# A change to a kernel

A Trainium2 kernel in raw Bass. Each change is traced through the code before it is run; then its result is given, and at the end why.

## The inputs

The reference program's inputs, by name, type and shape:

~~~text
x: float32 [32, 128, 256]
ctx_1024: float32 [32, 128, 256]
L0_attn_Wq: float32 [256, 256]
L0_attn_bq: float32 [256]
L0_attn_Wk: float32 [256, 256]
L0_attn_bk: float32 [256]
L0_attn_Wv: float32 [256, 256]
L0_attn_bv: float32 [256]
L0_attn_Wo: float32 [256, 256]
L0_attn_bo: float32 [256]
L0_xattn_Wk: float32 [256, 256]
L0_xattn_Wv: float32 [256, 256]
L0_xattn_bv: float32 [256]
L0_xattn_Wq: float32 [256, 256]
L0_xattn_bq: float32 [256]
L0_xattn_Wo: float32 [256, 256]
L0_xattn_bo: float32 [256]
L0_ffn_norm1_w: float32 [256]
L0_ffn_norm2_w: float32 [256]
L0_ffn_wq: float32 [256, 256]
L0_ffn_wk: float32 [256, 256]
L0_ffn_wv: float32 [256, 256]
L0_ffn_wo: float32 [256, 256]
L0_ffn_router_w: float32 [256, 8]
L0_ffn_sh_gate: float32 [256, 512]
L0_ffn_sh_up: float32 [256, 512]
L0_ffn_sh_down: float32 [512, 256]
L0_ffn_e_gate: float32 [8, 256, 512]
L0_ffn_e_up: float32 [8, 256, 512]
L0_ffn_e_down: float32 [8, 512, 256]
~~~

## The kernel

This version passes the check below. Parts that the changes do not touch are left out, as marked.

~~~python
from contextlib import ExitStack
import concourse.bass as bass
from concourse import mybir
F32 = mybir.dt.float32
F32R = mybir.dt.float32r
I32 = mybir.dt.int32
BF16 = mybir.dt.bfloat16
ALU = mybir.AluOpType
ACT = mybir.ActivationFunctionType
AX = mybir.AxisListType
P = 128
B, S, D = 32, 128, 256
H, DH = 16, 16
DK = D // P
PAIRS = B // 2
# ... lines 16 to 24 left out
UT = TOK
FH = FT // 2
SHARED = B * S // UT
BEFORE = 8
FULL = 2 * B * S // UT - 1
HALF = E + 1
TILES = FULL + HALF
UNITS = SHARED + TILES
ROWS = FULL * UT + HALF * P
ROW = D + 2
SLOTS = ROWS // P
PICKS = 2 * B
CHUNK = 16
PIECE = 4
LATE_SUMS = 9
SENT_BEHIND = 4
SECOND_FROM = 2
KINDS = ("w_gate", "w_up", "w_down")
# ... lines 43 to 49 stand in the diff
        ("qx", 3), ("o1_1", 2), ("to1_0", 2), ("sx", 3), ("tm_0", 4), ("s3_1", 4), ("to1_1", 2), ("turn_h2", 6),
        ("turn_px", 3), ("v3", 4), ("pvx", 3), ("logits", 6), ("s3t_0", 4), ("qk1_0", 0), ("tm_1", 4), ("out1", 2),
        ("s3t_1", 4), ("qk1_1", 0), ("s1_0", 1), ("s1_1", 1), ("pv3_0", 4), ("out3", 5), ("turn_lg", 6),
        ("turn_h", 3), ("pv3_1", 4), ("v1", 0),],
    "act": [
        ("o1hi_1", 3), ("h2e", 7), ("pxe", 4), ("o3_hi", 6), ("v3e", 5), ("ctx_hi", 3), ("lgc", 7), ("exp3_00", 5),
        ("exp3_01", 5), ("exp3_02", 5), ("exp3_03", 5), ("exp3_10", 5), ("exp3_11", 5), ("sq_h", 4), ("exp3_12", 5),
        ("exp3_13", 5), ("norm_h", 4), ("exp1_0", 2), ("h_hi", 4), ("pvc_0", 5), ("exp1_1", 2), ("pvc_1", 5),
        ("t1e_0", 2), ("x1_hi", 3), ("q3_0e", 4), ("t1e_1", 2), ("q3_1e", 4), ("k3_0e", 4), ("k3_1e", 4),
        ("x_hi", 0), ("sq_h2", 6), ("qxe", 3), ("norm_h2", 6), ("o1hi_0", 2), ("expx", 3),],
    "dve": [
        ("max3_0", 5), ("o1e_1", 3), ("o1lo_0", 3), ("maxx", 4), ("qs_0", 5), ("max3_1", 5), ("recx", 4),
        ("o1lo_1", 3), ("z2", 4), ("bn2", 4), ("qs_1", 5), ("qk1_0e", 1), ("y1", 3), ("bn1", 3), ("qk1_1e", 1),
        ("o3_lo", 6), ("max1_0", 2), ("sub1_0", 2), ("max1_1", 2), ("sub1_1", 2), ("x3", 6), ("lge", 7),
        ("den1_0", 2), ("h_lo", 4), ("e3_0", 5), ("r3_0", 5), ("v1e", 1), ("e3_1", 5), ("x1_lo", 3), ("r3_1", 5),
        ("den1_1", 2), ("o1e_0", 2), ("voe", 3),],
    "pool": [
        ("norm_x2", 5), ("root1", 4), ("root_h", 5), ("norm_x1", 4), ("x_lo", 1), ("root_h2", 7), ("o3e_0", 6),
# ... lines 68 to 101 left out
def bank_users():
    last, found = {}, {}
    for it in range(PAIRS + MAX_LAG):
        for job, lag in SCHEDULE["pe"]:
            if 0 <= it - lag < PAIRS:
                found[job, it - lag] = sorted({last[b] for b in BANK[job] if b in last})
                last.update((b, (job, it - lag)) for b in BANK[job])
    return found
def in_order(engine):
    return [(job, it - lag) for it in range(PAIRS + MAX_LAG) for job, lag in SCHEDULE[engine] if 0 <= it - lag < PAIRS]
# ... lines 112 to 116 left out
def phase_a(nc, t, scratch, sem, kept):
    ctx = ExitStack()
    def sb(name, shape, dt=F32):
        return ctx.enter_context(nc.sbuf_tensor(name, shape, dt))
    with ctx:
# ... lines 122 to 177 left out
        x2_x3, h2_in = (kept["late"][:, 2 * D * i:2 * D * (i + 1)].rearrange("p (b d) -> p b d", b=2) for i in range(2))
        h2_t = kept["late"][:, 4 * D:6 * D].rearrange("p (d n) -> p d n", d=DK)
        stats = {n: sb(f"stats_{n}", [P, 2, 6]) for n in ("y1", "z2")}
        mean_var = {n: sb(f"mean_var_{n}", [P, 2, 2]) for n in ("y1", "z2")}
        var_eps = {n: sb(f"var_eps_{n}", [P, 2]) for n in ("y1", "z2", "h", "h2")}
        rstd = {n: sb(f"rstd_{n}", [P, 2]) for n in ("y1", "z2", "h", "h2")}
# ... lines 184 to 190 left out
        factor = {n: p3t[:, i // 2, 4 * (i % 2):4 * (i % 2) + 4, :].rearrange("p h n -> p (h n)").rearrange("p (d n) -> p d n", d=DK)
                  for i, n in enumerate(("xq", "xk", "xv", "xo"))}
# ... lines 193 to 196 left out
        counters = {family: sem(f"{family[0]}_done") for family in sorted(set(FAMILY.values())) if family[0] not in RINGS}
        done = {job: counters[FAMILY[job]] for job in JOBS if job not in RINGS}
        loaded = {job: [sem(f"{job}_{i}") for i in range(BUFS[b])] for job, b in RINGS.items()}
        const_loaded, factor_loaded = sem("const_loaded"), sem("factor_loaded")
        first_loaded, second_loaded, rest_loaded = sem("first_loaded"), sem("second_loaded"), sem("rest_loaded")
        raw_hi_done, raw_lo_done = sem("raw_hi_done"), sem("raw_lo_done")
        factors_ready, product_hi_done, product_done = (sem(n) for n in ("factors_ready", "product_hi_done", "product_done"))
        zeros_set = sem("zeros_set")
        eps_done, half_step_done = sem("eps_done"), sem("half_step_done")
# ... lines 206 to 228 left out
        with nc.Block() as block:
            @block.sync
            def _(sp):
# ... lines 232 to 241 left out
                def step(job, pair):
# ... lines 243 to 256 left out
                    elif job == "store_q1":
                        after(sp, "qk1_0e", pair)
                        after(sp, "qk1_1e", pair)
                        for i, n in enumerate(("q1", "k1")):
# ... lines 261 to 293 left out
                def load_kept():
                    for last in ("qk1_0", "qk1_1", "v1"):
                        after(sp, last, PAIRS - 1)
                    for k, n in enumerate(KINDS):
# ... lines 298 to 301 left out
                for it in range(PAIRS + MAX_LAG):
                    if it == PAIRS + 3:
                        load_kept()
                    for job, lag in SCHEDULE["sp"]:
                        if 0 <= it - lag < PAIRS:
# ... lines 307 to 500 left out
            def _(act):
# ... lines 502 to 506 left out
                def split_products():
                    act.wait_ge(factors_ready, 1)
                    for i, (n, scale) in enumerate((("wqx", D ** -0.5), ("wvo", 1.0))):
# ... lines 510 to 515 left out
                def step(job, pair):
# ... lines 517 to 572 left out
                    elif job in ("norm_h", "norm_h2"):
# ... lines 574 to 576 left out
                        for a in range(2):
                            ins = act.activation(dst[:, a, :], src[:, a, :], ACT.Copy, scale=rstd[name][:, a:a + 1])
# ... lines 579 to 663 left out
            def _(dve):
                def low(i):
                    n = split_order[i]
                    dve.wait_ge(raw_hi_done, i + 1)
                    dve.scalar_tensor_tensor(out=w_lo[n][:, :, :], in0=raw[n], scalar=scales.get(n, 1.0),
                                             in1=w_hi[n][:, :, :].bitcast(F32), op0=ALU.mult, op1=ALU.subtract).then_inc(raw_lo_done, 1)
                def low_products():
# ... lines 671 to 673 left out
                    for i, (n, scale) in enumerate((("wqx", D ** -0.5), ("wvo", 1.0))):
                        dve.wait_ge(product_hi_done, i + 1)
                        dve.scalar_tensor_tensor(out=w_lo[n][:, :, :], in0=psum[:, 512 * i:512 * (i + 1)].rearrange("p (d n) -> p d n", d=DK),
                                                 scalar=scale, in1=w_hi[n][:, :, :].bitcast(F32), op0=ALU.mult, op1=ALU.subtract)\
# ... lines 678 to 691 left out
                def moments(job, name, src, ready, user, pair):
                    after(dve, ready, pair)
                    free(dve, user, pair)
                    for a in range(2):
                        ins = dve.bn_stats(stats[name][:, a, :], src[:, a, :])
                    half_step(ins)
                    for a in range(2):
                        ins = dve.bn_aggr(mean_var[name][:, a, :], stats[name][:, a, :])
                    ins.then_inc(done[job], 1)
                def step(job, pair):
# ... lines 702 to 729 left out
                    elif job in ("o1e_0", "o1e_1"):
# ... lines 731 to 734 left out
                        dve.tensor_tensor(p1[:, a, :].rearrange("p (c d) -> p c d", d=DH),
                                          bank[f"o1_{a}"].rearrange("p (c d) -> p c d", d=DH),
                                          rden1[:, a, :].unsqueeze(2).to_broadcast([P, 32, DH]), ALU.mult).then_inc(done[job], 1)
# ... lines 738 to 767 left out
                    elif job == "z2":
                        after(dve, "pvx", pair)
                        after(dve, "recx", pair)
                        for a in range(2):
                            rows = x1[:, pair % BUFS["x1"], a, :]
                            ins = dve.scalar_tensor_tensor(out=rows, in0=bank["pvx"][:, a * D:(a + 1) * D],
                                                           scalar=rden_x[:, a:a + 1], in1=rows,
                                                           op0=ALU.mult, op1=ALU.add)
# ... lines 776 to 778 left out
                    elif job == "h_lo":
                        after(dve, "h_hi", pair)
                        for dk in range(DK):
                            ins = dve.scalar_tensor_tensor(out=parts["h"][1][:, dk, :], in0=bank["turn_h"][:, dk * TOK:(dk + 1) * TOK],
                                                           scalar=norm1[:, dk:dk + 1], in1=parts["h"][0][:, dk, :].bitcast(F32),
                                                           op0=ALU.mult, op1=ALU.subtract)
# ... lines 785 to 798 left out
                    elif job in ("qs_0", "qs_1"):
# ... lines 800 to 803 left out
                        for half in range(2):
                            ins = dve.scalar_tensor_tensor(out=qs[:, a, half:NG:2, :],
                                                           in0=bank[f"tm_{a}"][:, 0:DK * S].rearrange("p (c n) -> p c n", c=DK),
                                                           scalar=head_mask[:, 1 - half:2 - half],
                                                           in1=q3[:, half:NG:2, a * S:(a + 1) * S], op0=ALU.mult, op1=ALU.add)
                        ins.then_inc(done[job], 1)
                    elif job in ("e3_0", "e3_1"):
                        a = int(job[3])
                        after(dve, f"pvc_{a}", pair)
                        dve.scalar_tensor_tensor(out=rden3[:, a, :], in0=bank[f"pv3_{a}"][:, DK * S:2 * DK * S],
                                                 scalar=head_mask[:, 0:1], in1=rden3[:, a, :], op0=ALU.mult, op1=ALU.add)\
# ... lines 815 to 845 left out
            def _(pool):
                roots = [0]
                def root(job, name, src, scale, eps, ready, user, pair):
# ... lines 849 to 851 left out
                    pool.tensor_scalar(var_eps[name][:, :], src, scale, eps, ALU.mult, ALU.add).then_inc(eps_done, 1)
                    pool.wait_ge(eps_done, roots[0])
                    pool.tensor_tensor(rstd[name][:, :], var_eps[name][:, :], half_power[:, :], ALU.pow).then_inc(done[job], 1)
                def normalize(job, name, src, dst, ready, pair):
                    after(pool, ready, pair)
                    for a in range(2):
                        ins = pool.tensor_scalar(dst[:, a, :], src[:, a, :], mean_var[name][:, a, 0:1], rstd[name][:, a:a + 1],
                                                 ALU.subtract, ALU.mult)
                    ins.then_inc(done[job], 1)
                def step(job, pair):
# ... lines 862 to 875 left out
                    elif job == "root1":
                        root(job, "y1", mean_var["y1"][:, :, 1], 1.0, 1e-5, "bn1", "norm_x1", pair)
                    elif job == "root2":
                        root(job, "z2", mean_var["z2"][:, :, 1], 1.0, 1e-5, "bn2", "norm_x2", pair)
# ... lines 880 to 883 left out
                    elif job == "norm_x1":
                        free(pool, "turn_x1", pair, BUFS["x1"])
                        free(pool, "norm_x2", pair, BUFS["x1"])
                        normalize(job, "y1", x_res[:, pair % BUFS["x_res"], :, :], x1[:, pair % BUFS["x1"], :, :], "root1", pair)
                    elif job == "norm_x2":
                        for user in ("x3", "sum", "norm_h"):
                            free(pool, user, pair, BUFS["x2"])
                        normalize(job, "z2", x1[:, pair % BUFS["x1"], :, :], x2[:, pair % BUFS["x2"], :, :], "root2", pair)
                    elif job in ("o3e_0", "o3e_1"):
# ... lines 893 to 899 left out
                        pool.tensor_tensor(rows, rows, rden3[:, a, :].rearrange("p (g n) -> p g n", g=DK), ALU.mult).then_inc(done[job], 1)
# ... lines 901 to 911 left out
    def all_stored(engine):
        for job in ("store_sum", "store_h2", "store_h2t"):
            after(engine, job, PAIRS - 1)
# ... lines 915 to 919 left out
def phase_b(nc, t, scratch, sem, kept, all_stored, out):
    ctx = ExitStack()
    def sb(name, shape, dt=F32):
        return ctx.enter_context(nc.sbuf_tensor(name, shape, dt))
    with ctx:
        WC = DK * DFF
# ... lines 926 to 932 left out
        acc = sb("acc", [P, B, D])
# ... lines 934 to 949 left out
        y_rows = kept["late"][:, :].rearrange("p (i j d) -> p i j d", i=3, j=2)
# ... lines 951 to 969 left out
        late = spent[:, WC + 4 * ROW:3 * WC]
        more_than = late[:, 0:E * SHARED].rearrange("p (e j) -> p e j", e=E)
        past = late[:, E * SHARED:E * SHARED + TILES * E].rearrange("p (i e) -> p i e", e=E)
# ... lines 973 to 990 left out
        which = sb("which", [P, SLOTS, 2])
# ... lines 992 to 995 left out
        stats = sb("stats_b", [P, B, 6])
        mean_var = sb("mean_var_b", [P, B, 2])
        var_eps = sb("var_eps_b", [P, B])
        rstd = sb("rstd_b", [P, B])
        half_power = sb("half_power_b", [P, B])
        neg_mean = sb("neg_mean", [P, B])
        shift = sb("shift", [P, B])
        gate = [ctx.enter_context(nc.psum_tensor(f"gate{i}", [P, FH * UT], F32)) for i in range(2)]
        up = [ctx.enter_context(nc.psum_tensor(f"up{i}", [P, FH * UT], F32)) for i in range(2)]
        down = [ctx.enter_context(nc.psum_tensor(f"down{i}", [P, 2 * D], F32)) for i in range(2)]
        turned = [ctx.enter_context(nc.psum_tensor(f"turned{i}", [P, DK * UT], F32)) for i in range(2)]
        loaded = sem("b_loaded")
        tokens_loaded = kept["tokens_loaded"]
        weighed, weights_stored = sem("weighed"), sem("weights_stored")
        hits_done, lefts_done, hits_by_row, hits_by_pick = (sem(n) for n in ("hits_done", "lefts_done", "hits_by_row", "hits_by_pick"))
        inverted, inverse_done = sem("inverted"), sem("inverse_done")
        raw_loaded = [sem(f"w_loaded{i}") for i in range(3)]
        rows_loaded = [sem(f"rows_loaded{i}") for i in range(2)]
        w_hi_done, w_lo_done = sem("w_hi_done"), sem("w_lo_done")
        turned_done, tok_hi_done, tok_lo_done = sem("turned_b"), sem("tok_hi_done"), sem("tok_lo_done")
        gate_up_ready, silu_done, prod_done = sem("gate_up_ready"), sem("silu_done"), sem("prod_done")
        act_hi_done, act_lo_done = sem("act_hi_done"), sem("act_lo_done")
        down_ready, down_read = sem("down_ready"), sem("down_read")
        sent = [sem(f"sent{i}") for i in range(3)]
        sums_added = sem("sums_added")
        route, route_max, route_exp, ratio_ready, ratio_exp = (
            sem(n) for n in ("route", "route_max", "route_exp", "ratio_ready", "ratio_exp"))
        chosen_done, ranked, rank_read, table_done = (
            sem(n) for n in ("chosen_done", "ranked", "rank_read", "table_done"))
        ones_b_set, pool_set = sem("ones_b_set"), sem("pool_set")
        TOTALS = [range(8, 10), range(10, 13), range(0, 4), range(4, BEFORE), range(13, PAIRS)]
        total_of = {pair: g for g, pairs in enumerate(TOTALS) for pair in pairs}
        total_loaded = [sem(f"total_loaded{g}") for g in range(len(TOTALS))]
        act_turned, half_lo_done = sem("act_turned"), sem("half_lo_done")
        var_done, eps_b_done, rstd_b_done, norm_done, out_stored = (
            sem(n) for n in ("var_done", "eps_b_done", "rstd_b_done", "norm_done", "out_stored"))
        KEPT = 16 * len(KINDS)
        def raw_of(use):
            return [kept["weights"][:, k, :] for k in range(3)] if use == 0 else raws[(use - 1) % 3]
        FIRST_TILE, AFTER_TILES = BEFORE, BEFORE + TILES
        ORDER = [*range(FULL - 3 * HALF), *(x for h in range(HALF) for x in (*range(FULL - 3 * (HALF - h), FULL - 3 * (HALF - h) + 3), FULL + h))]
        def tile_of(n):
            return n - FIRST_TILE if FIRST_TILE <= n < AFTER_TILES else None
        def pair_of(n):
            return n if n < FIRST_TILE else n - TILES
        def weights_of(n):
            i = tile_of(n)
            return (ws_hi, ws_lo) if i is None else (we_hi[:, i % 2], we_lo[i % 2])
        def split_count(n, kind):
            i = tile_of(n)
            return kind + 1 if i is None else 3 + 3 * i + kind + 1
        def gate_at(k):
            return 2 * k + 1
        def up_at(k):
            return 2 * k + 2
        first_results, second_results = (scratch["results"][i * P * B:(i + 1) * P * B, :].rearrange("(p b) d -> p b d", p=P) for i in range(2))
        def parts_of(n):
            i = tile_of(n)
            return 2 if i is None or ORDER[i] < FULL else 1
        def is_half(n):
# ... lines 1056 to 1061 stand in the diff
            return 16 * sum(parts_of(FIRST_TILE + k) for k in range(i % 3, i, 3))
        def rows_upto(i):
            return 16 * sum(parts_of(FIRST_TILE + k) for k in range(i % 2, i + 1, 2))
        def block_of(i):
            return min(ORDER[i], FULL) * UT // P + max(ORDER[i] - FULL, 0)
        def turned_upto(n):
            return tile_of(n) + 1
        def used(b, n):
            return b[:, 0:FH * P * parts_of(n)]
        def low_products(k):
            n = k // 2
            if is_half(n):
                return half_lo_done, halves_upto(n)
            return act_lo_done, k + 1 - 2 * halves_upto(n)
        def product_read(k):
            n = k // 2
            return (act_turned, halves_upto(n)) if is_half(n) else low_products(k)
        with nc.Block() as block:
            @block.sync
            def _(sp):
# ... lines 1082 to 1088 left out
                def load_expert(i):
                    e = sp.value_load(expert_table[0:1, ORDER[i]:ORDER[i] + 1], min_val=1, max_val=E)
                    for k, n in enumerate(KINDS):
# ... lines 1092 to 1095 left out
                sp.dma_start(scratch["h2"][:, :, D:ROW], choice_weights[:, :, :]).then_inc(weights_stored, 16)
                load_unit(3, 3)
                sp.wait_ge(table_done, 1)
                load_expert(0)
                for u in range(4, BEFORE):
                    load_unit(u, u)
                sp.wait_ge(inverse_done, 1)
                load_expert(1)
                load_expert(2)
                for u in range(BEFORE, BEFORE + 2):
                    load_unit(u, u)
                for i in range(2, TILES):
                    if i == LATE_SUMS:
                        sp.dma_start(acc[:, 2 * BEFORE:B, :], scratch["sum"][:, 2 * BEFORE:B, :]).then_inc(loaded, 16)
                    if i + 1 < TILES:
                        sp.wait_ge(w_lo_done, split_count(FIRST_TILE + i - 2, 2))
                        load_expert(i + 1)
# ... lines 1113 to 1119 stand in the diff
            def _(pe):
                def turn(n):
                    i = tile_of(n)
                    if i is None:
                        return
                    pe.wait_ge(rows_loaded[i % 2], rows_upto(i))
                    src = slot_rows[:, i % 2, :, :]
                    if n >= 2:
                        pe.wait_ge(tok_lo_done, n - 1)
                        if is_half(n - 2):
                            pe.wait_ge(half_lo_done, halves_upto(n - 2))
                    for dk in range(DK):
                        for j in range(parts_of(n)):
                            mm = pe.transpose(turned[n % 2][:, dk * UT + j * P:dk * UT + (j + 1) * P],
                                              src[:, j, dk * P:(dk + 1) * P], ident[:, :])
                    mm.then_inc(turned_done, 1)
                def gate_up(n, h):
# ... lines 1137 to 1142 left out
                    for kind, bank in ((0, gate[h]), (1, up[h])):
# ... lines 1144 to 1146 left out
                        if is_half(n):
                            for m, (wp, hp, dk) in enumerate(terms):
# ... lines 1149 to 1151 left out
                        else:
                            for fi, (m, (wp, hp, dk)) in ((x, y) for x in range(FH) for y in enumerate(terms)):
                                f = h * FH + fi
                                mm = pe.matmul(bank[:, fi * UT:(fi + 1) * UT], wp[:, kind, dk * DFF + f * P:dk * DFF + (f + 1) * P],
                                               hp[:, n % 2, dk, :], start=(m == 0), stop=(m == 3 * DK - 1))
                        mm.then_inc(gate_up_ready, 1)
                def turn_products(n):
                    pe.wait_ge(prod_done, 2 * n + 2)
                    for f in range(FT):
                        mm = pe.transpose(turned[n % 2][:, f * P:(f + 1) * P], prod[:, f // FH, f % FH * P:(f % FH + 1) * P], ident[:, :])
                    mm.then_inc(act_turned, 1)
                def down_unit(n):
                    w_hi, w_lo = weights_of(n)
                    pe.wait_ge(w_lo_done, split_count(n, 2))
                    pe.wait_ge(*low_products(2 * n + 1))
                    if n >= 2:
                        pe.wait_ge(down_read, n - 1)
                    for j in range(parts_of(n)):
                        m = 0
# ... lines 1171 to 1178 stand in the diff
                    for q in chunks:
                        pe.wait_ge(lefts_done, q + 1)
                        pe.wait_ge(hits_by_row, q * CHUNK // B + 1)
                        pe.wait_ge(hits_by_pick, q * CHUNK // B + 1)
                        for k in range(q * CHUNK, (q + 1) * CHUNK):
                            mm = pe.matmul(table, lefts[:, k, :], spread[:, k, :], start=(k == 0), stop=(k == PICKS - 1))
                    mm.then_inc(inverted, 1)
                def count_choices():
                    pe.wait_ge(loaded, 16 * 3)
                    pe.wait_ge(ones_b_set, 1)
                    pe.wait_ge(chosen_done, 1)
                    picks = chosen[:, :, :].rearrange("p e b -> p (e b)")
                    pe.matmul(down[1][:, 0:E * B], tri[:, :], picks, start=True, stop=True)
                    pe.matmul(down[1][:, E * B:2 * E * B], ones[:, :], picks, start=True, stop=True).then_inc(ranked, 1)
                for n in range(UNITS):
                    gate_up(n, 0)
                    if n == 1:
                        count_choices()
# ... lines 1197 to 1207 left out
                    elif tokens_first(n):
                        if n > FIRST_TILE:
                            down_unit(n - 1)
                        if n + 1 < UNITS:
                            turn(n + 1)
                        gate_up(n, 1)
                    else:
                        gate_up(n, 1)
                        if n + 1 < UNITS:
# ... lines 1217 to 1222 left out
                down_unit(UNITS - 1)
            @block.scalar
            def _(act):
                def split(n, kind):
# ... lines 1227 to 1230 left out
                    if i is not None and i >= 2:
                        if kind < 2:
                            act.wait_ge(gate_up_ready, up_at(2 * n - 3))
                        else:
                            act.wait_ge(down_ready, n - 1)
                    act.activation(w_hi[:, kind, :], raw_of(use)[kind], ACT.Copy).then_inc(w_hi_done, 1)
                def token_hi(n):
# ... lines 1238 to 1246 left out
                    for dk in range(DK):
                        ins = act.activation(tok_hi[:, n % 2, dk, 0:width], turned[n % 2][:, dk * UT:dk * UT + width], ACT.Copy,
# ... lines 1249 to 1256 left out
                def product_hi(n, h):
                    k = 2 * n + h
                    act.wait_ge(prod_done, k + 1)
                    if n >= 2:
                        act.wait_ge(down_ready, n - 1)
                    act.activation(act_hi[:, n % 2, h * FH:(h + 1) * FH, :], prod[:, h, :].rearrange("p (f n) -> p f n", f=FH), ACT.Copy).then_inc(act_hi_done, 1)
                def half_hi(n):
                    act.wait_ge(act_turned, halves_upto(n))
                    act.wait_ge(down_ready, n - 1)
                    act.activation(act_hi[:, n % 2, :, 0:P], turned[n % 2][:, :].rearrange("p (f n) -> p f n", f=FT), ACT.Copy)\
                       .then_inc(act_hi_done, 2)
                def weigh_tile(n):
                    i = tile_of(n)
                    act.wait_ge(down_ready, n + 1)
                    if i == 0:
                        act.wait_ge(down_read, FIRST_TILE)
# ... lines 1273 to 1275 left out
                    for j in range(parts_of(n)):
                        ins = act.activation(y_rows[:, i % 3, j, :], down[n % 2][:, j * D:(j + 1) * D], ACT.Copy,
                                             scale=slot_weights[:, i, j:j + 1])
                    ins.then_inc(down_read, 1)
                def normalize(ranks):
                    for k in ranks:
                        pair = FINISH[k]
                        act.wait_ge(rstd_b_done, k // 2 + 1)
                        for n in range(2 * pair, 2 * pair + 2):
                            ins = act.activation(acc[:, n, :], acc[:, n, :], ACT.Identity, bias=shift[:, n:n + 1],
                                                 scale=rstd[:, n:n + 1])
                        ins.then_inc(norm_done, 1)
# ... lines 1288 to 1303 left out
                def split_next(n, kind):
                    if n + 1 < UNITS and tile_of(n + 1) is not None:
                        split(n + 1, kind)
                def tokens_next(n):
                    if n + 1 < UNITS:
                        token_hi(n + 1)
                for n in range(UNITS):
# ... lines 1311 to 1336 left out
                        product_hi(n, 0)
                        if n == AFTER_TILES:
                            weigh_tile(n - 1)
                        silu_half(n, 1)
                        split_next(n, 2)
                        product_hi(n, 1)
                        if FIRST_TILE < n < AFTER_TILES:
                            weigh_tile(n - 1)
                    else:
                        product_hi(n, 0)
                        split_next(n, 1)
                        silu_half(n, 1)
                        tokens_next(n)
                        product_hi(n, 1)
                        if n < AFTER_TILES:
                            weigh_tile(n - 1)
                        split_next(n, 2)
# ... lines 1354 to 1360 stand in the diff
                def step_of_route(instruction):
                    own[0] += 1
                    instruction.then_inc(route, 1)
                    dve.wait_ge(route, own[0])
                def wide(x):
                    return x[:, :].unsqueeze(2).to_broadcast([P, B, E])
                def best(n):
                    top = f"top{n + 1}"
                    step_of_route(dve.tensor_reduce(rows[top][:, :], pr[:, :, :], AX.X, ALU.max))
                    step_of_route(dve.tensor_tensor(eq[:, :, :], pr[:, :, :], wide(rows[top]), ALU.is_equal))
                    step_of_route(dve.scalar_tensor_tensor(out=eq[:, :, :], in0=eq[:, :, :], scalar=-float(E),
                                                           in1=expert_iota, op0=ALU.mult, op1=ALU.add))
                    step_of_route(dve.tensor_reduce(rows["at"][:, :], eq[:, :, :], AX.X, ALU.min))
                    step_of_route(dve.tensor_tensor(one_hot[n][:, :, :], eq[:, :, :], wide(rows["at"]), ALU.is_equal))
                def choose_first():
                    dve.wait_ge(loaded, 16 * 3)
                    dve.wait_ge(route_exp, 1)
                    step_of_route(dve.tensor_reduce(rows["sum"][:, :], pr[:, :, :], AX.X, ALU.add))
                    step_of_route(dve.reciprocal(rows["sum"][:, :], rows["sum"][:, :]))
                    step_of_route(dve.tensor_tensor(pr[:, :, :], pr[:, :, :], wide(rows["sum"]), ALU.mult))
                    best(0)
                def choose_second():
                    step_of_route(dve.scalar_tensor_tensor(out=pr[:, :, :], in0=one_hot[0][:, :, :], scalar=-2.0,
                                                           in1=pr[:, :, :], op0=ALU.mult, op1=ALU.add))
# ... lines 1385 to 1393 left out
                def count_tiles():
                    dve.wait_ge(ranked, 1)
                    before = down[1][:, 0:E * B]
                    total = down[1][:, E * B:2 * E * B]
                    step_of_route(dve.tensor_tensor_scan(out=upto, data0=c["restart"], data1=total, initial=0.0,
                                                         op0=ALU.mult, op1=ALU.add))
# ... lines 1400 to 1408 left out
                    def upto_of(dst, src):
                        step_of_route(dve.tensor_tensor_scan(out=f[dst], data0=c["ones"], data1=f[src], initial=0.0,
                                                             op0=ALU.mult, op1=ALU.add))
                    step_of_route(dve.tensor_reduce(f["full"], more_than[:, :, :], AX.X, ALU.add))
                    step_of_route(dve.scalar_tensor_tensor(out=f["rest"], in0=f["full"], scalar=-float(UT), in1=count,
                                                           op0=ALU.mult, op1=ALU.add))
# ... lines 1415 to 1419 left out
                    step_of_route(dve.tensor_tensor(f["grown"], f["grown"], f["large"], ALU.mult))
                    step_of_route(dve.scalar_tensor_tensor(out=f["half"], in0=f["rest"], scalar=0.0, in1=f["large"],
                                                           op0=ALU.is_gt, op1=ALU.add))
                    step_of_route(dve.scalar_tensor_tensor(out=f["half"], in0=f["grown"], scalar=-2.0, in1=f["half"],
                                                           op0=ALU.mult, op1=ALU.add))
                    step_of_route(dve.tensor_tensor(f["full"], f["full"], f["grown"], ALU.add))
                    upto_of("full_upto", "full")
                def find_slots():
                    f = {n: x[:, :] for n, x in few.items()}
                    step_of_route(dve.tensor_scalar(f["over"], f["full_upto"], float(FULL), 2.0, ALU.is_gt, ALU.mult))
                    step_of_route(dve.tensor_tensor(f["half"], f["half"], f["over"], ALU.add))
                    step_of_route(dve.tensor_tensor(few["half"][:, 1:E], few["half"][:, 1:E], few["over"][:, 0:E - 1], ALU.subtract))
                    step_of_route(dve.tensor_tensor_scan(out=f["half_upto"], data0=c["ones"], data1=f["half"], initial=0.0,
                                                         op0=ALU.mult, op1=ALU.add))
                    step_of_route(dve.tensor_scalar(f["full_rows"], f["full"], float(UT), None, ALU.mult))
                    step_of_route(dve.scalar_tensor_tensor(out=f["full_base"], in0=f["full_upto"], scalar=float(UT), in1=f["full_rows"],
                                                           op0=ALU.mult, op1=ALU.subtract))
                    step_of_route(dve.tensor_tensor(f["half_base"], f["half_upto"], f["half"], ALU.subtract))
                    step_of_route(dve.tensor_scalar(f["half_base"], f["half_base"], float(P), float(FULL * UT), ALU.mult, ALU.add))
                    step_of_route(dve.scalar_tensor_tensor(out=f["half_base"], in0=f["full_upto"], scalar=-float(UT), in1=f["half_base"],
                                                           op0=ALU.mult, op1=ALU.add))
# ... lines 1441 to 1444 left out
                    step_of_route(dve.tensor_tensor(further, further, by_token("half_base"), ALU.mult))
                    step_of_route(dve.tensor_tensor(slot[:, :, :], slot[:, :, :], by_token("full_base"), ALU.add))
                    step_of_route(dve.tensor_tensor(slot[:, :, :], slot[:, :, :], further, ALU.add))
                    for n in range(2):
                        step_of_route(dve.tensor_tensor(eq[:, :, :], one_hot[n][:, :, :],
                                                        slot[:, :, :].rearrange("p e b -> p b e"), ALU.mult))
                        step_of_route(dve.tensor_reduce(slot_of[:, n, :], eq[:, :, :], AX.X, ALU.add))
                def find_blocks():
# ... lines 1453 to 1455 left out
                    step_of_route(dve.scalar_tensor_tensor(out=slot_place[:, :, :], in0=slot_block[:, :, :], scalar=-float(P),
                                                           in1=slot_of[:, :, :], op0=ALU.mult, op1=ALU.add))
# ... lines 1458 to 1465 left out
                def read_inverse():
                    dve.wait_ge(inverted, len(INVERT))
                    table = turned[(FIRST_TILE + 1) % 2]
                    by_row, by_pick = table[:, 0:SLOTS], table[:, SLOTS:2 * SLOTS]
                    v = {n: x[:, :] for n, x in inverse.items()}
                    dve.tensor_copy(v["to"], by_pick).then_inc(route, 1)
# ... lines 1472 to 1475 left out
                    dve.scalar_tensor_tensor(out=v["token"], in0=by_row, scalar=float(B), in1=v["to"], op0=ALU.mult, op1=ALU.add)\
                       .then_inc(route, 1)
                    dve.tensor_tensor(v["dump"], v["none"], c["dump"], ALU.mult).then_inc(route, 1)
                    own[0] += 3
                    step_of_route(dve.tensor_tensor(which[:, :, 0], v["none"], v["second"], ALU.add))
                    dve.tensor_scalar(which[:, :, 0], which[:, :, 0], -1.0, 1.0, ALU.mult, ALU.add).then_inc(route, 1)
                    own[0] += 1
                    step_of_route(dve.scalar_tensor_tensor(out=v["token"], in0=v["second"], scalar=-float(B), in1=v["token"],
                                                           op0=ALU.mult, op1=ALU.add))
                    dve.tensor_scalar(source_row[:, :], v["token"], -1.0, 0.0, ALU.add, ALU.max).then_inc(inverse_done, 1)
                    step_of_route(dve.scalar_tensor_tensor(out=v["to"], in0=v["second"], scalar=float(B * S), in1=v["token"],
                                                           op0=ALU.mult, op1=ALU.add))
                    step_of_route(dve.tensor_scalar(v["to"], v["to"], -1.0, None, ALU.add))
                    dve.tensor_tensor(result_row[:, :], v["to"], v["dump"], ALU.add).then_inc(inverse_done, 1)
                def weigh_slots(i):
                    parts, at = parts_of(FIRST_TILE + i), block_of(i)
                    dve.wait_ge(rows_loaded[i % 2], rows_upto(i))
                    step_of_route(dve.tensor_tensor(weighing[:, 0:parts, :], slot_rows[:, i % 2, 0:parts, D:ROW],
                                                    which[:, at:at + parts, :], ALU.mult))
# ... lines 1495 to 1504 left out
                def weigh():
# ... lines 1506 to 1509 left out
                    dve.tensor_tensor(second, rows["ratio"][:, :], first, ALU.mult).then_inc(weighed, 1)
# ... lines 1511 to 1517 left out
                def token_lo(n):
# ... lines 1519 to 1526 left out
                    for dk in range(DK):
                        ins = dve.scalar_tensor_tensor(out=tok_lo[:, n % 2, dk, 0:width], in0=turned[n % 2][:, dk * UT:dk * UT + width],
                                                       scalar=norm2[:, dk:dk + 1], in1=tok_hi[:, n % 2, dk, 0:width].bitcast(F32),
                                                       op0=ALU.mult, op1=ALU.subtract)
                    ins.then_inc(tok_lo_done, 1)
                def product(n, h):
# ... lines 1533 to 1537 left out
                    dve.tensor_tensor(used(prod[:, h, :], n), used(silu[:, h, :], n), used(up[h][:, :], n), ALU.mult).then_inc(prod_done, 1)
                def half_lo(n):
                    dve.wait_ge(act_hi_done, 2 * n + 2)
                    dve.tensor_tensor(act_lo[:, n % 2, :, 0:P], turned[n % 2][:, :].rearrange("p (f n) -> p f n", f=FT),
# ... lines 1542 to 1546 left out
                def read_down(n):
                    dve.wait_ge(down_ready, n + 1)
                    src = down[n % 2][:, :].rearrange("p (j d) -> p j d", j=2)
                    pair = acc[:, 2 * pair_of(n):2 * pair_of(n) + 2, :]
                    if n < FIRST_TILE:
                        dve.tensor_copy(pair, src).then_inc(down_read, 1)
                    else:
                        dve.wait_ge(down_read, n)
                        dve.wait_ge(total_loaded[total_of[pair_of(n)]], 32)
                        dve.tensor_tensor(pair, src, pair, ALU.add).then_inc(down_read, 1)
                def moments(pair):
                    if pair < FIRST_TILE:
                        dve.wait_ge(total_loaded[total_of[pair]], 32)
                    else:
                        dve.wait_ge(down_read, pair + TILES + 1)
                    for n in range(2 * pair, 2 * pair + 2):
                        ins = dve.bn_stats(stats[:, n, :], acc[:, n, :])
                    step_of_route(ins)
                    for n in range(2 * pair, 2 * pair + 2):
                        ins = dve.bn_aggr(mean_var[:, n, :], stats[:, n, :])
                    ins.then_inc(var_done, 1)
                def finish(ranks):
                    for k in ranks:
                        moments(FINISH[k])
                ROUTING = {(0, 0): (choose_second,), (0, 1): (weigh, count_tiles), (1, 0): (find_slots,), (1, 1): (find_blocks, place),
                           (2, 0): (lambda: hit_blocks(0),), (2, 1): (lambda: hit_blocks(1),), (3, 0): (lambda: hit_places(0),),
                           (3, 1): (lambda: hit_places(1),), (4, 0): (lambda: hit_places(2),), (4, 1): (lambda: hit_places(3),),
                           (5, 1): (read_inverse,)}
                largest()
                token_lo(0)
                for kind in range(3):
                    split_lo(0, kind)
                choose_first()
                def split_next(n, kind):
                    if n + 1 < UNITS and tile_of(n + 1) is not None:
                        split_lo(n + 1, kind)
                def tokens_next(n):
                    if n + 1 < UNITS:
# ... lines 1585 to 1590 stand in the diff
                        tokens_next(n)
                        product_lo(n, 0)
                        for part in ROUTING.get((n, 0), ()):
                            part()
                        product(n, 1)
                        product_lo(n, 1)
                        for part in ROUTING.get((n, 1), ()):
                            part()
                    elif n == FIRST_TILE - 1:
                        split_next(n, 0)
                        product_lo(n, 0)
                        read_down(n - 2)
                        product(n, 1)
                        product_lo(n, 1)
                        split_next(n, 1)
                        read_down(n - 1)
                        tokens_next(n)
                        split_next(n, 2)
# ... lines 1609 to 1619 left out
                        split_next(n, 2)
                    elif tokens_first(n):
                        split_next(n, 0)
                        tokens_next(n)
                        split_next(n, 1)
                        product_lo(n, 0)
                        product(n, 1)
                        if n == FIRST_TILE:
                            read_down(n - 1)
                        split_next(n, 2)
                        product_lo(n, 1)
                    else:
                        split_next(n, 0)
                        product_lo(n, 0)
                        product(n, 1)
                        tokens_next(n)
                        split_next(n, 1)
# ... lines 1637 to 1649 stand in the diff
                pool.memset(half_power[:, :], -0.5).then_inc(pool_set, 1)
                pool.wait_ge(loaded, 16 * 3)
                for half in range(2):
                    pool.wait_ge(hits_done, half + 1)
                    for at in range(half * B, (half + 1) * B, PIECE):
                        picks = slice(at, at + PIECE)
                        ins = pool.tensor_tensor(spread[:, picks, SLOTS:2 * SLOTS], hits[:, picks, :],
                                                 c["pick"][:, picks].unsqueeze(2).to_broadcast([P, PIECE, SLOTS]), ALU.mult)
                    ins.then_inc(hits_by_pick, 1)
                all_stored(pool)
                pool.wait_ge(weights_stored, 16)
                pool.wait_ge(inverse_done, 2)
                by_token = scratch["h2"].rearrange("p b d -> (p b) d")
                def fetch_tile(i):
                    if i >= 2:
                        pool.wait_ge(tok_lo_done, FIRST_TILE + i - 1)
                    for j in range(parts_of(FIRST_TILE + i)):
# ... lines 1667 to 1670 left out
                def send_tile(i):
                    pool.wait_ge(down_read, FIRST_TILE + i + 1)
# ... lines 1673 to 1677 left out
                for i in range(TILES + SENT_BEHIND):
# ... lines 1679 to 1684 left out
                    if k % 2 == 1 and k // 2 < BEFORE:
                        b = slice(k // 2 * 2, k // 2 * 2 + 2)
                        pool.dma_start(acc[:, b, :], scratch["sum"][:, b, :], accum_op=ALU.add).then_inc(sums_added, 16)
# ... lines 1688 to 1691 left out
                def add_results(which, g):
                    b = slice(2 * TOTALS[g][0], 2 * TOTALS[g][-1] + 2)
                    if which == 1:
                        pool.wait_ge(total_loaded[g], 16)
                    pool.dma_start(acc[:, b, :], (first_results, second_results)[which][:, b, :], accum_op=ALU.add).then_inc(total_loaded[g], 16)
# ... lines 1697 to 1702 left out
                def root(k):
                    n = slice(2 * FINISH[2 * k], 2 * FINISH[2 * k] + 4)
                    pool.wait_ge(var_done, 2 * k + 2)
                    pool.tensor_scalar(neg_mean[:, n], mean_var[:, n, 0], -1.0, None, ALU.mult)
                    pool.tensor_scalar(var_eps[:, n], mean_var[:, n, 1], 1.0, 1e-5, ALU.mult, ALU.add).then_inc(eps_b_done, 1)
                    pool.wait_ge(eps_b_done, 2 * k + 1)
                    pool.tensor_tensor(rstd[:, n], var_eps[:, n], half_power[:, n], ALU.pow).then_inc(eps_b_done, 1)
                    pool.wait_ge(eps_b_done, 2 * k + 2)
                    pool.tensor_tensor(shift[:, n], neg_mean[:, n], rstd[:, n], ALU.mult).then_inc(rstd_b_done, 1)
                for k in range(PAIRS // 2):
                    root(k)
def decoder(nc, t, out):
    scratch = {
# ... lines 1716 to 1718 left out
        "h2": nc.dram_tensor("h2_scratch", (P, B, ROW), F32, kind="Internal").ap(),
        "h2t": nc.dram_tensor("h2t_scratch", (PAIRS, P, DK, TOK), F32, kind="Internal").ap(),
# ... lines 1721 to 1723 left out
    with ExitStack() as ctx:
        def sem(name):
            return ctx.enter_context(nc.semaphore(name))
        def sb(name, shape):
            return ctx.enter_context(nc.sbuf_tensor(name, shape, F32))
# ... lines 1729 to 1731 left out
        kept = {"room": freed("kept_room", [P, 3, DK * DFF]),
                "weights": sb("kept_weights", [P, 3, DK * DFF]),
                "ident": sb("ident", [P, P]), "norm2": sb("norm2", [P, DK]), "logit": sb("logit", [P, B, E]),
                "tokens": sb("kept_tokens", [P, 2, DK, TOK]), "tokens_loaded": [sem(f"tokens_loaded{i}") for i in range(2)],
                "late": sb("kept_late", [P, 6 * D]), "loaded": sem("kept_loaded")}
        all_stored = phase_a(nc, t, scratch, sem, kept)
        phase_b(nc, t, scratch, sem, kept, all_stored, out)
# ... lines 1739 to 1809 left out
~~~

## The check

Each version is built for the chip and then run in the instruction-level simulator with its race detector on. The run must end, and the outputs must be finite and agree with the reference within bounds. A version can fail by a data race, a semaphore race, a deadlock, NaN or inf, wrong values, a read of memory that it has not written, or a refusal by the build. The simulator fills memory that was never written with NaN and refuses most reads of bytes that still belong to an earlier tile.

## Change 1, to the kernel above

~~~diff
--- before.py
+++ after.py
@@ -43,7 +43,7 @@
 OTHER_HALF = [*range(DH, 2 * DH), *range(DH)]
 FINISH = (8, 9, 0, 1, 2, 3, 10, 11, 4, 5, 6, 7, 12, 13, 14, 15)
 FINISHED = (0, 0, 0, 2, 4, 8, 12, 14)
-NORMALIZED = (0, 0, 0, 0, 2, 4, 8, 12)
+NORMALIZED = (0, 0, 0, 0, 0, 4, 8, 12)
 SCHEDULE = {
     "pe": [
         ("t1_0", 2), ("turn_x1", 3), ("q3", 4), ("t1_1", 2), ("k3", 4), ("o1_0", 2), ("vo", 3), ("s3_0", 4),
@@ -1056,6 +1056,10 @@
             return parts_of(n) == 1
         def tokens_first(n):
             return n == FIRST_TILE or is_half(n - 1)
+        def down_rows(n, j):
+            if n == UNITS - 1 and j == 1:
+                return turned[0][:, 0:D]
+            return down[n % 2][:, j * D:(j + 1) * D]
         def halves_upto(n):
             return sum(is_half(k) for k in range(FIRST_TILE, n + 1))
         def sent_upto(i):
@@ -1113,7 +1117,7 @@
                 for u in range(BEFORE + 2, PAIRS):
                     load_unit(u, u + TILES)
                 for k, pair in enumerate(FINISH):
-                    sp.wait_ge(norm_done, k + 1)
+                    sp.wait_ge(norm_done, k + 1 if k < PAIRS - 2 else PAIRS)
                     sp.dma_start(out[:, 2 * pair:2 * pair + 2, :], acc[:, 2 * pair:2 * pair + 2, :]).then_inc(out_stored, 16)
                 sp.wait_ge(out_stored, 16 * PAIRS)
             @block.tensor
@@ -1171,8 +1175,10 @@
                         for ap, wp in ((act_hi, w_hi), (act_hi, w_lo), (act_lo, w_hi)):
                             for f in range(FT):
                                 m += 1
-                                mm = pe.matmul(down[n % 2][:, j * D:(j + 1) * D], ap[:, n % 2, f, j * P:(j + 1) * P],
+                                mm = pe.matmul(down_rows(n, j), ap[:, n % 2, f, j * P:(j + 1) * P],
                                                wp[:, 2, f * D:(f + 1) * D], start=(m == 1), stop=(m == 3 * FT))
+                        if n == UNITS - 1 and j == 0:
+                            mm.then_inc(down_ready, 1)
                     mm.then_inc(down_ready, 1)
                 def invert(chunks):
                     table = turned[(FIRST_TILE + 1) % 2][:, 0:2 * SLOTS]
@@ -1354,7 +1360,7 @@
                     late = n - AFTER_TILES
                     if late >= 1:
                         normalize(range(NORMALIZED[late - 1], NORMALIZED[late]))
-                normalize(range(NORMALIZED[-1], PAIRS))
+                normalize(range(NORMALIZED[-1], PAIRS - 1))
             @block.vector
             def _(dve):
                 own = [0]
@@ -1585,6 +1591,8 @@
                         token_lo(n + 1)
                 for n in range(UNITS):
                     product(n, 0)
+                    if n == UNITS - 1:
+                        read_down(n - 2)
                     if n < FIRST_TILE - 1:
                         if n >= 2:
                             read_down(n - 2)
@@ -1637,13 +1645,28 @@
                         product_lo(n, 1)
                         split_next(n, 2)
                     late = n - AFTER_TILES
-                    if late >= 2:
+                    if late >= 2 and n < UNITS - 1:
                         read_down(n - 2)
+                    if n == UNITS - 1:
+                        read_down(n - 1)
                     if late >= 1:
                         finish(range(FINISHED[late - 1], FINISHED[late]))
-                read_down(UNITS - 2)
-                read_down(UNITS - 1)
-                finish(range(FINISHED[-1], PAIRS))
+                finish(range(FINISHED[-1], PAIRS - 1))
+                last = range(2 * FINISH[-1], 2 * FINISH[-1] + 2)
+                for j, b in enumerate(last):
+                    dve.wait_ge(down_ready, UNITS + j)
+                    dve.wait_ge(total_loaded[total_of[FINISH[-1]]], 32)
+                    dve.tensor_tensor(acc[:, b, :], down_rows(UNITS - 1, j), acc[:, b, :], ALU.add)\
+                       .then_inc(down_read, 1)
+                    dve.wait_ge(down_read, UNITS + j)
+                    ins = dve.bn_stats(stats[:, b, :], acc[:, b, :])
+                    step_of_route(ins)
+                    ins = dve.bn_aggr(mean_var[:, b, :], stats[:, b, :])
+                ins.then_inc(var_done, 1)
+                dve.wait_ge(rstd_b_done, PAIRS // 2)
+                for b in last:
+                    ins = dve.tensor_scalar(acc[:, b, :], acc[:, b, :], rstd[:, b:b + 1], shift[:, b:b + 1], ALU.mult, ALU.add)
+                ins.then_inc(norm_done, 1)
             @block.gpsimd
             def _(pool):
                 pool.memset(ones[:, :], 1.0).then_inc(ones_b_set, 1)
~~~

### Trace

1. Hunks in order.
 - `NORMALIZED` entry 4 goes from 2 to 0.
 - `down_rows(n, j)` puts the second row block of the last unit in `turned[0][:, 0:D]`.
 - SP waits on `norm_done` for `k + 1` while `k < PAIRS - 2`, else for `PAIRS`.
 - `down_unit` writes through `down_rows`, and the last unit increments `down_ready` twice.
 - The Scalar engine's closing `normalize` stops at `PAIRS - 1`.
 - DVE does `read_down(n - 2)` early at `n == UNITS - 1`, then `read_down(n - 1)` at the end of that trip.
 - DVE finishes the last pair itself: add, `bn_stats`, `bn_aggr`, `tensor_scalar`, and an increment of `norm_done`.

2. Numbers. `B=32`, `S=128`, `PAIRS=16`. `store_q1`, `acc[:, 2*pair:2*pair+2]` and the two-block units fit `UT=256`, so `SHARED=16` and `FULL=31`. The definition of `E` is left out; the counts below use only names relative to `UNITS`. `AFTER_TILES = BEFORE + TILES`, so `UNITS-1` has `late = SHARED - BEFORE - 1 = 7`. The shared pair of unit `UNITS-1` is `pair_of = 15`, and `FINISH[15] = 15`.

3. `turned[0]` as a matmul target. It is a PSUM tensor of `DK*UT = 512` fp32, one bank, and 256 columns fit. `down[n % 2]` is a different tensor. Is anything still reading `turned[0]`? `turn(n)` returns at once for shared units, so its last users belong to tiles at or before `AFTER_TILES-1`. PE waits `low_products(2n+1)` for the last unit, an increment from DVE. DVE reaches it after `token_lo` and `half_lo` of every tile, and those wait in turn on the Scalar engine's high parts. All readers have therefore finished. The first matmul has `start=(m == 1)`, which clears the bits of that bank only. Closed.

4. `down_ready`. Each unit before the last adds 1, giving `UNITS-1`. Block j=0 of the last unit makes `UNITS`, and j=1 makes `UNITS+1`. DVE waits `UNITS + j`, so j=0 waits on the first increment and j=1 on the second. DVE reads `down[..][:, 0:D]` while PE writes `turned[0]`, which are different banks. The Trainium skill's PSUM page makes a same-bank access by two engines the collision, and that does not occur here.

5. `down_read` and the moved reads. At `n = UNITS-2`, the loop does `read_down(UNITS-4)`. At `n = UNITS-1`, the early call does `read_down(UNITS-3)`: it needs `down_ready >= UNITS-2`. The PE lines placing `down_unit(n-1)` in the shared branch are left out, but product(UNITS-1, 0) and the earlier reads need no later value than before. After it `down_read = UNITS-2`. Then `read_down(UNITS-2)` comes after `product_lo(n, 1)` and makes `UNITS-1`. `down_unit(UNITS-1)` waits `down_read >= UNITS-2`, which is met by the early read that frees its bank. The two closing adds make `UNITS` and `UNITS+1`, and DVE waits exactly those before `bn_stats`. No circle appears.

6. Moments of the end. In the last trip `finish(range(12, 14))` takes pairs 12 and 13: `moments(13)` waits `down_read >= 13 + TILES + 1 = UNITS-2`, met. `finish(range(14, 15))` takes pair 14 and waits `UNITS-1`, met. `var_done` is then 15, and the last `bn_aggr` makes 16. `step_of_route` orders each `bn_stats` before its `bn_aggr`. `root(7)` waits 16 and raises `rstd_b_done` to 8, which is `PAIRS // 2`, the value DVE waits for. `shift` and `rstd` columns 28 to 31 are written by then. Closed.

7. The DVE `tensor_scalar` takes two `[P, 1]` fp32 scalars in SBUF with an SBUF input and output. It is legal, and it equals `scale * x + shift`. The Scalar engine no longer touches pair 15, so `acc` columns 30 and 31 have one writer at that point.

8. `NORMALIZED = (0,0,0,0,0,4,8,12)`. The calls cover 0..3 at late 5, 4..7 at late 6, 8..11 at late 7, then 12..14 at the close. That is every rank but 15, once. At late 7 rank 11 needs `rstd_b_done >= 6`, hence `var_done >= 12`, given by DVE at late 6. No hang.

9. `norm_done` now has two incrementing engines. The Scalar engine adds 15 (ranks 0 to 14) and DVE adds 1. SP waits 1, 2, ..., 14 for k = 0..13, then 16 twice. Can the DVE increment take part in a wait below 16? Its predecessors are `dve.wait_ge(rstd_b_done, PAIRS // 2)` and `down_ready >= UNITS+1`. The first is a Pool increment and depends on `var_done`, a DVE increment. The second depends on PE, which depends on `act_lo_done` and so on the Scalar engine's `product_hi(UNITS-1, 1)`.

10. After that `product_hi`, the Scalar engine still has `normalize(range(8, 12))` and `normalize(range(12, 15))` to run. Only ranks 0 to 7 are known done when DVE increments. Thus `norm_done` may read 8 from the Scalar engine plus 1 from DVE, and SP's wait for k = 8 (value 9) is met while rank 8 is still being normalized. The same holds for values 10 to 14, up to k = 13: 13 Scalar increments plus the DVE one make 14. No printed wait has DVE follow the Scalar engine's `norm_done`, nor the reverse. The guard `k < PAIRS - 2` covers only k = 14 and 15.

11. Does typical timing hide it? Ranks 12 and 13 need only `rstd_b_done >= 7`, so the Scalar engine has probably passed 14 before DVE reaches its increment; the values may well come out right. That gives no order. In the existing code the shared counter `down_read` carries explicit waits at its hand-overs (`dve.wait_ge(down_read, n)`, `act.wait_ge(down_read, FIRST_TILE)`). `norm_done` has none. The companion data hazard, SP's DMA reading `acc` of rank 13 under the Scalar write, follows from the same cause and needs the less likely timing.

12. Weighing. The bank reuse, counts and arithmetic close. What stays open is that the waits for 9 to 14 on `norm_done` can be met by different increments from two unordered engines. This is a property of the program rather than of one schedule, so the race detector is expected to report it as a semaphore race, ahead of any data race or wrong value.

Verdict before the run: it fails with a semaphore race (chance of passing: 13 in 100).

### Result

The version failed with a semaphore race.

~~~text
SemaphoreRace: DVE (I-20379) increments semaphore 253:norm_done from 14 to 15 and is not ordered after SP (I-12895)'s wait for it >= 9, which can be met by Activation (I-18852) (incremented it to 9) and also by this update: on hardware the wait may pass after either.
~~~

## Trying a fix

Steps 9 and 10 found this fault. The message's DVE update of `norm_done` from 14 to 15 is the closing `tensor_scalar` increment; SP's wait for 9 is `k = 8`, and Activation's increment to 9 is rank 8. The last pair needs a counter whose increments and waits are ordered.

~~~diff
--- before.py
+++ after.py
@@ -1118,5 +1118,5 @@
                     load_unit(u, u + TILES)
                 for k, pair in enumerate(FINISH):
-                    sp.wait_ge(norm_done, k + 1 if k < PAIRS - 2 else PAIRS)
+                    sp.wait_ge(*((norm_done, k + 1) if k < PAIRS - 1 else (var_done, PAIRS + 1)))
                     sp.dma_start(out[:, 2 * pair:2 * pair + 2, :], acc[:, 2 * pair:2 * pair + 2, :]).then_inc(out_stored, 16)
                 sp.wait_ge(out_stored, 16 * PAIRS)
@@ -1667,5 +1667,5 @@
                 for b in last:
                     ins = dve.tensor_scalar(acc[:, b, :], acc[:, b, :], rstd[:, b:b + 1], shift[:, b:b + 1], ALU.mult, ALU.add)
-                ins.then_inc(norm_done, 1)
+                ins.then_inc(var_done, 1)
             @block.gpsimd
             def _(pool):
~~~

`norm_done` now has only the Scalar engine's 15 increments, matching SP's waits 1 to 15. `var_done` stays with DVE: 16 moments, then 17 after `rstd_b_done` reaches 8, which orders it after Pool's last wait for 16. SP stores pair 15 at 17. No semaphore is added and no wait closes a circle. The remaining risk is a fault hidden behind the first, perhaps in the moved reads or the use of `turned[0]`, though their counts close. Chance of passing: 88 in 100.

The patched version passed the check.

The pass confirms that moving the last increment to `var_done` removes the semaphore race and that no second fault that the check can find was hidden; the patched version was not run on a chip. The patch cures the fault and keeps the overlap of DVE's last pair with the Scalar engine. It gives up only the joint wait for the last two stores. A DVE wait for `norm_done` at `PAIRS - 1` before its increment would also supply order, but would tie that increment to Activation's last rank; it was not run.

## Why change 1 failed

An increment that a `>=` wait did not count, and that could also meet it, must be ordered after that wait, or after the increments that the wait counted. This is the rule behind the message. Before the change Activation alone incremented `norm_done`, in rank order, which gave that order. The overview skill page calls the engines independent, synchronized only through semaphores. On a chip an early DVE increment would let SP store rows not yet normalized. That needs Activation to lag; such timing was not run.

The trace in hindsight. The verdict was right. Steps 9 and 10 decided it, and they hold. Step 11's guess that Activation "has probably passed 14" fits the printed "from 14 to 15". Step 5 left the placement of the preceding `down_unit` to omitted lines. The companion hazard, SP's DMA reading `acc` under Activation's write, was not reported; the patched version lacks it, since `norm_done` again counts Activation's ranks alone. The patched version keeps the `turned[0]` target, the `down_read` counts and the changed `NORMALIZED`, so for the check those doubts are settled.

To carry over. When a change moves the last item of a counted sequence to another engine but keeps the counter, compute the count guaranteed at the new increment and test every wait above it, not only the final ones.
